# A change to a kernel

A Trainium2 kernel in Tile for eight cores. Each change is traced through the code before it is run; then its result is given, and at the end why.

## The inputs

From the reference program:

~~~python
kernel_name = 'mk_recurrent_d1_jaxref_r2_4894c2'
_drawn_inputs = setup_float32
def setup_float32(seed: int=0):
    np.random.seed(seed)
    _w = jnp.asarray
    def _L0_attn_setup():
        import jax, jax.numpy as jnp
        import numpy as np
        LN_EPS = 1e-05
        key = jax.random.key(0)
        ks = jax.random.split(key, 5)
        B, S, E, H = (4, 512, 512, 16)
        sd = E ** (-0.5)
        return {'x': jax.random.normal(ks[0], (B, S, E), jnp.float32), 'Wq': jax.random.normal(ks[1], (E, E), jnp.float32) * sd, 'Wk': jax.random.normal(ks[2], (E, E), jnp.float32) * sd, 'Wv': jax.random.normal(ks[3], (E, E), jnp.float32) * sd, 'bias_table': jax.random.normal(ks[4], (2 * S - 1, H), jnp.float32) * 0.02, 'ln_gamma': jnp.ones((E,), jnp.float32), 'ln_beta': jnp.zeros((E,), jnp.float32)}
    _L0_attn_in = _L0_attn_setup()
    def _L0_ffn_setup():
        import jax, jax.numpy as jnp
        import numpy as np
        import math
        BETA = 0.9
        THRESHOLD = 1.0
        NUM_STEPS = 5
        ALPHA = 2.0
        @jax.custom_vjp
        def spike_fn(u):
            return (u > 0).astype(u.dtype)
        def _spike_fwd(u):
            return (spike_fn(u), u)
        def _spike_bwd(u, g):
            s = jnp.pi / 2.0 * ALPHA * u
            return (g * (ALPHA / 2.0) / (1.0 + s * s),)
        spike_fn.defvjp(_spike_fwd, _spike_bwd)
        key = jax.random.key(0)
        k1, k2, k3 = jax.random.split(key, 3)
        n_embd = 512
        x = jax.random.normal(k1, (4, 1024, n_embd), dtype=jnp.float32)
        W_fc = jax.random.normal(k2, (4 * n_embd, n_embd), dtype=jnp.float32) / math.sqrt(n_embd)
        W_proj = jax.random.normal(k3, (n_embd, 4 * n_embd), dtype=jnp.float32) / math.sqrt(4 * n_embd)
        return {'x': x, 'W_fc': W_fc, 'W_proj': W_proj}
    _L0_ffn_in = _L0_ffn_setup()
    _d = {'L0_attn_x': _L0_attn_in['x'], 'L0_attn_Wq': _L0_attn_in['Wq'], 'L0_attn_Wk': _L0_attn_in['Wk'], 'L0_attn_Wv': _L0_attn_in['Wv'], 'L0_attn_bias_table': _L0_attn_in['bias_table'], 'L0_attn_ln_gamma': _L0_attn_in['ln_gamma'], 'L0_attn_ln_beta': _L0_attn_in['ln_beta'], 'L0_ffn_W_fc': _L0_ffn_in['W_fc'], 'L0_ffn_W_proj': _L0_ffn_in['W_proj']}
    _x0 = _d['L0_attn_x']
    _d['L0_attn_x'] = jax.random.normal(jax.random.fold_in(jax.random.key(0), 1), (8, 1024, 512), dtype=_x0.dtype)
    del _x0
    return _d
def setup_float32(seed=0):
    import zlib
    import numpy as np
    out = dict(_drawn_inputs(seed))
    spreads = {'L0_attn_ln_gamma': (1.0, 0.2), 'L0_attn_ln_beta': (0.0, 0.1)}
    factors = {'L0_attn_Wq': 6.036, 'L0_attn_Wk': 5.863}
    for name, (base, spread) in spreads.items():
        noise = np.random.default_rng([zlib.crc32(name.encode()), seed]).standard_normal(out[name].shape)
        drawn = base * np.exp(spread * noise) if base else spread * noise
        out[name] = jnp.asarray(drawn.astype(out[name].dtype))
    for name, factor in factors.items():
        out[name] = (out[name] * factor).astype(out[name].dtype)
    return out
def setup_inputs():
    return {k: jnp.asarray(v).astype(jnp.bfloat16) for k, v in setup_float32(0).items()}
~~~

## The kernel

This version passes the check below.

~~~python
import contextlib
import numpy as np
import concourse.bass as bass
import concourse.tile as tile
from concourse import mybir
from concourse.masks import make_identity
BF = mybir.dt.bfloat16
F32 = mybir.dt.float32
I32 = mybir.dt.int32
U16 = mybir.dt.uint16
AF = mybir.ActivationFunctionType
ALU = mybir.AluOpType
PSUM = bass.MemoryType.PSUM
DRAM = bass.MemoryType.DRAM
S, E, H, D, F = 1024, 512, 16, 32, 2048
NB, EK, FT = 8, 4, 16
SCALE = E ** -0.5
LN_EPS = 1e-5
SHIFT = 4.0
SUM_LO, SUM_HI = 1e-30, 1e30
XW = 1152
TABW = 1280
MESH = ("core_a", "core_b", "hbm")
def input_shard_spec():
    return {
        "L0_attn_x": (MESH, None, None),
        "L0_attn_Wq": (("core_a", "core_b"), "hbm"),
        "L0_attn_Wk": (("core_a", "core_b"), "hbm"),
        "L0_attn_Wv": (("core_a", "core_b"), "hbm"),
        "L0_ffn_W_fc": (MESH, None),
        "L0_ffn_W_proj": (None, MESH),
    }
def _spike_count(y):
    mem = np.float32(0.0)
    count = 0
    for _ in range(5):
        reset = np.float32(1.0) if mem - np.float32(1.0) > 0 else np.float32(0.0)
        mem = np.float32(np.float32(np.float32(0.9) * mem) + y) - reset
        count += int(mem - np.float32(1.0) > 0)
    return count
def _spike_thresholds():
    found = []
    for k in range(1, 6):
        lo, hi = np.float32(0.0), np.float32(2.0)
        while np.nextafter(lo, hi) < hi:
            mid = np.float32((lo + hi) / np.float32(2.0))
            if _spike_count(mid) >= k:
                hi = mid
            else:
                lo = mid
        found.append(float(lo))
    return found
def kernel(tc, ins, outs):
    nc = tc.nc
    out = outs[0]
    x_in = ins["L0_attn_x"]
    groups = [list(range(8))]
    thresholds = _spike_thresholds()
    levels = [(k / 5.0) / (1.0 + np.exp(-k / 5.0)) for k in range(1, 6)]
    with contextlib.ExitStack() as stack:
        pool = lambda name, bufs, **kw: stack.enter_context(tc.tile_pool(name=name, bufs=bufs, **kw))
        const = pool("const", 1)
        small = pool("small", 8)
        work = pool("work", 2)
        ppool = pool("p", 26)
        xtoep = pool("xtoep", 2)
        gat = pool("gat", 2)
        dram = pool("dram", 1, space=DRAM)
        sc_pool = pool("sc", 3, space=PSUM)
        misc_pool = pool("misc", 2, space=PSUM)
        def misc(shape, dt=F32):
            return misc_pool.tile(shape, dt, name="misc", tag="misc")
        x_sb = const.tile([128, NB, E], BF, name="x_sb")
        wsh = ppool.tile([128, 3, 256], BF, name="wsh", tag="p")
        for i, nm in enumerate("kqv"):
            nc.scalar.dma_start(out=wsh[:, i, :], in_=ins["L0_attn_W" + nm][:, :])
        for t in range(NB):
            nc.sync.dma_start(out=x_sb[:, t, :], in_=x_in[0, t * 128:(t + 1) * 128, :])
        tab = work.tile([128, 8, H], BF, name="tab", tag="tab", bufs=1)
        rows = 2 * 512 - 1
        nc.scalar.dma_start(out=tab[:, 0:7, :], in_=ins["L0_attn_bias_table"][0:896, :].rearrange("(a p) h -> p a h", p=128))
        nc.scalar.dma_start(out=tab[0:127, 7, :], in_=ins["L0_attn_bias_table"][896:rows, :])
        fsh = ppool.tile([128, 2, 512], BF, name="fsh", tag="p")
        nc.scalar.dma_start(out=fsh[:], in_=ins["L0_ffn_W_fc"][:, :].rearrange("(i p) c -> p i c", p=128))
        psh = ppool.tile([128, 4, 256], BF, name="psh", tag="p")
        nc.scalar.dma_start(out=psh[:], in_=ins["L0_ffn_W_proj"][:, :].rearrange("(a p) c -> p a c", p=128))
        gamma = const.tile([128, E], BF, name="gamma")
        beta = const.tile([128, E], BF, name="beta")
        for t, nm in ((gamma, "gamma"), (beta, "beta")):
            nc.scalar.dma_start(out=t[:], in_=ins["L0_attn_ln_" + nm][:].unsqueeze(0).broadcast_to([128, E]))
        ident = const.tile([128, 128], BF, name="ident")
        make_identity(nc, ident[:])
        flip = const.tile([128, 128], BF, name="flip")
        nc.vector.tensor_copy(flip[:], ident[:, ::-1])
        negone = const.tile([128, 128], BF, name="negone")
        nc.vector.memset(negone[:], -1.0 / D)
        blk = const.tile([128, 128], BF, name="blk")
        nc.vector.memset(blk[:], 0.0)
        for j in range(4):
            nc.vector.memset(blk[32 * j:32 * j + 32, 32 * j:32 * j + 32], 1.0)
        nexpo = const.tile([128, 1], F32, name="nexpo")
        nc.gpsimd.memset(nexpo[:], -0.5)
        onecol = const.tile([128, 1], BF, name="onecol")
        nc.vector.memset(onecol[:], 1.0)
        def gather(dst, src):
            with tc.collective(replica_groups=groups, shared_outs=[dst[:]], sems=1) as cc:
                (recv,) = cc.sems
                inc = cc.remote_dma_broadcast_einops(dst[:], src, remote_sem=recv, repeat="R p f -> S p R f")
                cc.wait_inc(recv, inc, acquire=[dst[:]])
        wq_all = gat.tile([128, 8, 768], BF, name="wq_all", tag="big")
        wmine = ppool.tile([128, 3, 2, 128], BF, name="wmine", tag="p")
        ps = misc([128, 3, 2, 128], BF)
        for i in range(3):
            for j in range(2):
                nc.tensor.transpose(ps[:, i, j, :], wsh[:, i, j * 128:(j + 1) * 128], ident[:])
        nc.vector.tensor_copy(wmine[:], ps[:])
        gather(wq_all, wmine[:].rearrange("p i j c -> p (i j c)"))
        wview = wq_all[:].rearrange("p (a b) (i j c) -> p a b i j c", b=2, i=3, j=2)
        def wqkv(nm, g, e):
            return wview[:, g, e // 2, "kqv".index(nm), e % 2, :]
        xnT = const.tile([128, EK, S], BF, name="xnT")
        xnR = [ppool.tile([128, 2, 512], BF, name="xnR", tag="p") for _ in range(EK)]
        def norm_stats(src):
            st = small.tile([128, 6], F32, name="st", tag="st")
            nc.vector.bn_stats(st[:], src)
            mv = small.tile([128, 2], F32, name="mv", tag="mv")
            nc.vector.bn_aggr(mv[:], st[:])
            rstd = small.tile([128, 1], F32, name="rstd", tag="rstd")
            nc.gpsimd.tensor_scalar(rstd[:], mv[:, 1:2], LN_EPS, None, op0=ALU.add)
            nc.gpsimd.tensor_tensor(rstd[:], rstd[:], nexpo[:], op=ALU.pow)
            return mv, rstd
        for t in range(NB):
            mv, rstd = norm_stats(x_sb[:, t, :])
            xn = work.tile([128, E], BF, name="xn", tag="xn")
            nc.vector.tensor_scalar(xn[:], x_sb[:, t, :], mv[:, 0:1], rstd[:], op0=ALU.subtract, op1=ALU.mult)
            ps = sc_pool.tile([128, EK, 128], F32, name="xr", tag="sc")
            for e in range(EK):
                nc.tensor.matmul(ps[:, e, :], xn[:, e * 128:(e + 1) * 128], flip[:], start=e == 0, stop=e == EK - 1)
            for e in range(EK):
                nc.scalar.copy(xnR[e][:, t // 4, (t % 4) * 128:(t % 4 + 1) * 128], ps[:, e, :])
            ps = misc([128, EK, 128], BF)
            for e in range(EK):
                nc.tensor.transpose(ps[:, e, :], xn[:, e * 128:(e + 1) * 128], ident[:])
            nc.scalar.copy(xnT[:, :, t * 128:(t + 1) * 128], ps[:])
        kT = const.tile([128, 4, S], BF, name="kT")
        qT = const.tile([128, 4, S], BF, name="qT")
        kvar = const.tile([128, 4], F32, name="kvar")
        SH = {}
        def proj_k(g):
            yield 2.1
            for c in range(2):
                ps = misc([128, 512])
                for e in range(EK):
                    nc.tensor.matmul(ps[:], wqkv("k", g, e), xnR[e][:, c, :], start=e == 0, stop=e == EK - 1)
                nc.vector.tensor_copy(kT[:, g, c * 512:(c + 1) * 512], ps[:])
            junk = ppool.tile([128, S], BF, name="ksq", tag="p")
            ss = small.tile([128, 1], F32, name="ss", tag="ss")
            nc.vector.scalar_tensor_tensor(junk[:], kT[:, g, :], 1.0, kT[:, g, :], op0=ALU.mult, op1=ALU.mult, accum_out=ss[:])
            ssb = small.tile([128, 1], BF, name="ssb", tag="ssb")
            nc.vector.tensor_copy(ssb[:], ss[:])
            yield 0.1
            ps = misc([128, 1])
            nc.tensor.matmul(ps[:], blk[:], ssb[:], start=True, stop=True)
            nc.vector.tensor_scalar(kvar[:, g:g + 1], ps[:], SHIFT * SHIFT / (D * S), None, op0=ALU.mult)
        def proj_q(g, hf):
            yield 1.05
            cols = slice(hf * 512, hf * 512 + 512)
            ps = misc([128, 512])
            for e in range(EK):
                nc.tensor.matmul(ps[:], wqkv("q", g, e), xnT[:, e, cols], start=e == 0, stop=e == EK - 1)
            nc.vector.tensor_copy(qT[:, g, cols], ps[:])
            qsq = work.tile([128, 512], BF, name="qsq", tag="qsq")
            nc.vector.tensor_tensor(qsq[:], qT[:, g, cols], qT[:, g, cols], op=ALU.mult)
            yield 0.27
            ps2 = misc([128, 512])
            nc.tensor.matmul(ps2[:], blk[:], qsq[:], start=True, stop=True)
            sh = work.tile([128, 512], U16, name="shift", tag="shift", bufs=5)
            SH[(g, hf)] = sh[:].bitcast(BF)
            msq = work.tile([128, 512], BF, name="msq", tag="msq", bufs=1)
            nc.vector.tensor_scalar(msq[:], ps2[:], kvar[:, g:g + 1], None, op0=ALU.mult)
            half = work.tile([128, 512], U16, name="half", tag="half", bufs=1)
            nc.vector.tensor_scalar(half[:], msq[:].bitcast(U16), 1, None, op0=ALU.logical_shift_right)
            nc.vector.tensor_scalar(sh[:], half[:], float(0x1FBD), None, op0=ALU.add)
        V1 = const.tile([128, NB, H, 34], BF, name="V1")
        nc.gpsimd.memset(V1[:, :, :, 32:33], 1.0)
        def proj_v(tb):
            yield 1.05
            ps = misc([128, 512])
            for e in range(EK):
                nc.tensor.matmul(ps[:].rearrange("p (a c) -> p a c", a=4), xnR[e][:, tb // 4, (tb % 4) * 128:(tb % 4 + 1) * 128],
                                 wview[:, :, e // 2, 2, e % 2, :], start=e == 0, stop=e == EK - 1)
            nc.vector.tensor_copy(V1[:, tb, :, 0:32], ps[:].rearrange("p (h d) -> p h d", d=32))
        VP = []
        def prefix_v():
            yield 0.0
            Vp = gat.tile([128, NB - 1, E], BF, name="Vp", tag="big")
            VP.append(Vp)
            acc = ppool.tile([128, E], F32, name="vacc", tag="p")
            for i in range(7):
                v = V1[:, i, :, 0:32]
                av = acc[:].rearrange("p (h d) -> p h d", d=32)
                if i == 0:
                    nc.gpsimd.tensor_copy(av, v)
                else:
                    nc.gpsimd.tensor_tensor(av, av, v, op=ALU.add)
                nc.gpsimd.tensor_copy(Vp[:, i, :], acc[:])
        tabd = dram.tile([H, TABW], BF, name="tabd")
        def table():
            ps = misc([128, 8, 128], BF)
            for a in range(8):
                n = 128 if a < 7 else 127
                nc.tensor.transpose(ps[0:H, a, 0:n], tab[0:n, a, :], ident[0:n, 0:n])
            tabT = work.tile([H, TABW], BF, name="tabT", tag="tabT", bufs=1)
            flat = ps[0:H].rearrange("p a c -> p (a c)")
            nc.vector.tensor_copy(tabT[:, 0:rows], flat[:, 0:rows])
            nc.vector.tensor_copy(tabT[:, rows:TABW], flat[:, rows - 1:rows].broadcast_to([H, TABW - rows]))
            nc.sync.dma_start(out=tabd[:], in_=tabT[:])
        wfcT = const.tile([128, 8, EK * 256], BF, name="wfcT")
        wpT = const.tile([128, 8, 2 * E], BF, name="wpT")
        def share_fc():
            mine = ppool.tile([128, EK, 2, 128], BF, name="fmine", tag="p")
            for i in range(2):
                ps = misc([128, EK, 128], BF)
                for e in range(EK):
                    nc.tensor.transpose(ps[:, e, :], fsh[:, i, e * 128:(e + 1) * 128], ident[:])
                nc.vector.tensor_copy(mine[:, :, i, :], ps[:])
            gather(wfcT, mine[:].rearrange("p e i c -> p (e i c)"))
        def share_proj():
            mine = ppool.tile([128, 2, 4, 128], BF, name="pmine", tag="p")
            for i in range(2):
                ps = misc([128, 4, 128], BF)
                for a in range(4):
                    nc.tensor.transpose(ps[:, a, :], psh[:, a, i * 128:(i + 1) * 128], ident[:])
                nc.vector.tensor_copy(mine[:, i, :, :], ps[:])
            gather(wpT, mine[:].rearrange("p i a c -> p (i a c)"))
        o_bias = const.tile([128, NB, E], BF, name="o_bias")
        o_sb = const.tile([128, NB, E], BF, name="o_sb")
        started = set()
        def half_heads(t, pr, hf):
            return t[:, hf * 4:hf * 4 + 4, pr * 64:pr * 64 + 64]
        def bias_pair(pr):
            ps = None
            for jj in range(2):
                h = pr * 2 + jj
                xt = xtoep.tile([128, XW], BF, name="xt", tag="xt")
                src = bass.AP(tabd.tensor, tabd.offset + h * TABW, [[1, 128], [1, XW]])
                nc.sync.dma_start(out=xt[:], in_=src)
                yield 0.9
                if jj == 0:
                    ps = misc([128, NB, 2, 32])
                for dd in range(0, -8, -1):
                    nb = NB + dd
                    nc.tensor.matmul(ps[:, 0:nb, jj, :], xt[:, (dd + 7) * 128:(dd + 8) * 128], V1[:, -dd:NB, h, 0:32],
                                     start=dd == 0, stop=False)
                nc.tensor.matmul(ps[:, 1:NB, jj, :], xt[:, 1024:1152], VP[0][:, :, h * 32:h * 32 + 32], start=False, stop=True)
            nc.vector.tensor_copy(o_bias[:, :, pr * 64:pr * 64 + 64], ps[:].rearrange("p s j d -> p s (j d)"))
            started.add(pr)
            for hf in range(2):
                if (pr, hf) in started:
                    ov = half_heads(o_sb, pr, hf)
                    nc.gpsimd.tensor_tensor(ov, ov, half_heads(o_bias, pr, hf), op=ALU.add)
        P = {}
        def burst(u, tb):
            hf, g = divmod(u, 4)
            pp = [ppool.tile([128, 2, 512], BF, name="p", tag="p") for _ in range(2)]
            P[(u, tb)] = pp
            sc = [sc_pool.tile([128, 2, 512], F32, name="sc", tag="sc") for _ in range(2)]
            for j in range(4):
                r = slice(32 * j, 32 * j + 32)
                nc.tensor.matmul(sc[j // 2][:, j % 2, :], kT[r, g, tb * 128:(tb + 1) * 128], qT[r, g, hf * 512:hf * 512 + 512],
                                 start=True, stop=False, tile_position=(32 * j, 0))
            for j in range(4):
                r = slice(32 * j, 32 * j + 32)
                nc.tensor.matmul(sc[j // 2][:, j % 2, :], negone[r, :], SH[(g, hf)][r, :],
                                 start=False, stop=True, tile_position=(32 * j, 0))
            for i in range(2):
                nc.scalar.activation(pp[i][:], sc[i][:], AF.Exp, scale=SCALE)
        rsum = const.tile([128, 2, H, 4], F32, name="rsum")
        def pv(u, i):
            hf, g = divmod(u, 4)
            pr = g * 2 + i
            ps = None
            for jj in range(2):
                yield 0.85
                if jj == 0:
                    ps = misc([128, 2, 4, 33])
                for sb in range(4):
                    for tb in range(NB):
                        nc.tensor.matmul(ps[:, jj, sb, :], P[(u, tb)][i][:, jj, sb * 128:(sb + 1) * 128], V1[:, tb, 2 * pr + jj, 0:33],
                                         start=tb == 0, stop=tb == NB - 1)
            rs = rsum[:, hf, 2 * pr:2 * pr + 2, :]
            nc.vector.tensor_copy(rs, ps[:, :, :, 32])
            rcp = small.tile([128, 2, 4], F32, name="rcp", tag="rcp")
            nc.vector.reciprocal(rcp[:], rs)
            rb = rcp[:].unsqueeze(3).broadcast_to([128, 2, 4, 32])
            ov = half_heads(o_sb, pr, hf).rearrange("p s (j d) -> p j s d", j=2)
            if pr in started:
                bv = half_heads(o_bias, pr, hf).rearrange("p s (j d) -> p j s d", j=2)
                tmp = work.tile([128, 2, 4, 32], F32, name="tmp", tag="tmp")
                nc.vector.tensor_tensor(tmp[:], ps[:, :, :, 0:32], rb, op=ALU.mult)
                nc.gpsimd.tensor_tensor(ov, bv, tmp[:], op=ALU.add)
            else:
                nc.vector.tensor_tensor(ov, ps[:, :, :, 0:32], rb, op=ALU.mult)
            started.add((pr, hf))
        hT = {}
        def fc(hf, ft, late=False):
            yield 1.05
            if ft % 2 == 0:
                hT[(hf, ft // 2)] = ppool.tile([128, 2, 512], BF, name="hT", tag="p")
            ps = misc([128, 512])
            for e in range(EK):
                nc.tensor.matmul(ps[:], wfcT[:, ft // 2, e * 256 + (ft % 2) * 128:e * 256 + (ft % 2) * 128 + 128],
                                 xnT[:, e, hf * 512:hf * 512 + 512], start=e == 0, stop=e == EK - 1)
            u = work.tile([128, 512], BF, name="u", tag="u")
            dst = hT[(hf, ft // 2)][:, ft % 2, :]
            if late:
                nc.scalar.activation(u[:], ps[:], AF.Relu)
                eng = nc.vector if ft % 2 else nc.gpsimd
                eng.tensor_tensor(dst, u[:], u[:], op=ALU.mult)
            else:
                nc.vector.tensor_scalar(u[:], ps[:], 0.0, None, op0=ALU.max)
                nc.gpsimd.tensor_tensor(dst, u[:], u[:], op=ALU.mult)
        G = {}
        def proj(hf, tt):
            ps = misc([128, 512])
            for ft in range(FT):
                nc.tensor.matmul(ps[:], hT[(hf, ft // 2)][:, ft % 2, tt * 128:(tt + 1) * 128],
                                 wpT[:, ft // 2, (ft % 2) * E:(ft % 2 + 1) * E], start=ft == 0, stop=ft == FT - 1)
            y = ppool.tile([128, 512], F32, name="y", tag="p")
            nc.scalar.copy(y[:], ps[:])
            gt = work.tile([128, E], BF, name="g", tag="g", bufs=4)
            G[hf * 4 + tt] = gt
            nc.vector.tensor_scalar(gt[:], y[:], thresholds[0], float(levels[0]), op0=ALU.is_gt, op1=ALU.mult)
            for k in range(1, 5):
                lv = work.tile([128, 512], BF, name="lv", tag="lv")
                nc.vector.tensor_scalar(lv[:], y[:], thresholds[k], float(levels[k]), op0=ALU.is_gt, op1=ALU.mult)
                nc.vector.tensor_tensor(gt[:], gt[:], lv[:], op=ALU.max)
        def normed(sb):
            mv, rstd = norm_stats(o_sb[:, sb, :])
            z = work.tile([128, E], BF, name="z", tag="z", bufs=3)
            nc.vector.tensor_scalar(z[:], o_sb[:, sb, :], mv[:, 0:1], rstd[:], op0=ALU.subtract, op1=ALU.mult)
            nc.vector.tensor_tensor(z[:], z[:], gamma[:], op=ALU.mult)
            nc.vector.tensor_tensor(z[:], z[:], beta[:], op=ALU.add)
            return z
        def finish(sb, z):
            fin = gat.tile([128, E], BF, name="fin", tag="fin")
            every = gat.tile([128, 8, E], BF, name="every", tag="big")
            nc.vector.tensor_tensor(z[:], z[:], G[sb][:], op=ALU.mult)
            nc.vector.tensor_tensor(fin[:], z[:], x_sb[:, sb, :], op=ALU.add)
            gather(every, fin[:])
            nc.sync.dma_start(out=out[:, sb * 128:(sb + 1) * 128, :].rearrange("r p e -> p r e"), in_=every[:])
        def check_sums():
            ok = work.tile([128, 128], F32, name="ok", tag="ok", bufs=1)
            rs = rsum[:].rearrange("p a h s -> p (a h s)")
            nc.vector.tensor_scalar(ok[:], rs, SUM_LO, None, op0=ALU.is_ge)
            nc.vector.scalar_tensor_tensor(ok[:], rs, SUM_HI, ok[:], op0=ALU.is_le, op1=ALU.mult)
            low = small.tile([128, 1], BF, name="low", tag="low", bufs=1)
            nc.vector.tensor_reduce(low[:], ok[:], axis=mybir.AxisListType.X, op=ALU.min)
            ps = misc([1, 1])
            nc.tensor.matmul(ps[:], low[:], onecol[:], start=True, stop=True)
            flag = small.tile([1, 1], I32, name="flag", tag="flag", bufs=1)
            nc.vector.tensor_copy(flag[:], ps[:])
            return flag
        def true_max_attention():
            with tc.For_i(0, NB, 1) as sb:
                qs = work.tile([128, 4, 128], BF, name="qs", tag="qsq")
                nc.vector.tensor_copy(qs[:], qT[:, :, bass.ds(sb * 128, 128)])
                slots = [ppool.tile([128, 2, 512], BF, name="slow_p", tag="p") for _ in range(4)]
                for h in range(H):
                    g, j = divmod(h, 4)
                    r = slice(32 * j, 32 * j + 32)
                    sc = sc_pool.tile([128, 2, 512], F32, name="sc", tag="sc")
                    for c in range(2):
                        nc.tensor.matmul(sc[:, c, :], qs[r, g, :], kT[r, g, c * 512:(c + 1) * 512],
                                         start=True, stop=True, tile_position=(32 * j, 0))
                    mx = small.tile([128, 1], F32, name="mx", tag="mx")
                    nc.vector.tensor_reduce(mx[:], sc[:].rearrange("p a c -> p (a c)"), axis=mybir.AxisListType.X, op=ALU.max)
                    nc.vector.tensor_scalar(mx[:], mx[:], -SCALE, None, op0=ALU.mult)
                    p, pT = slots[h % 2], slots[2 + h % 2]
                    nc.scalar.activation(p[:], sc[:], AF.Exp, scale=SCALE, bias=mx[:])
                    for c in range(2):
                        ps = misc([128, 4, 128], BF)
                        for i in range(4):
                            nc.tensor.transpose(ps[:, i, :], p[:, c, i * 128:(i + 1) * 128], ident[:])
                        nc.vector.tensor_copy(pT[:, c, :], ps[:].rearrange("p i c -> p (i c)"))
                    ps = misc([128, 33])
                    for tb in range(NB):
                        nc.tensor.matmul(ps[:], pT[:, tb // 4, (tb % 4) * 128:(tb % 4 + 1) * 128], V1[:, tb, h, 0:33],
                                         start=tb == 0, stop=tb == NB - 1)
                    rc = small.tile([128, 1], F32, name="rc", tag="rc")
                    nc.vector.reciprocal(rc[:], ps[:, 32:33])
                    sl = (slice(None), bass.ds(sb, 1), slice(h * 32, h * 32 + 32))
                    nc.vector.scalar_tensor_tensor(o_sb[sl].rearrange("p s d -> p (s d)"), ps[:, 0:32], rc[:],
                                                   o_bias[sl].rearrange("p s d -> p (s d)"), op0=ALU.mult, op1=ALU.add)
        from collections import deque
        def run(gen):
            for _ in gen:
                pass
        class Filler:
            def __init__(self):
                self.items = deque()
                self.cost = None
                self.gen = None
            def add(self, gen, front=False):
                (self.items.appendleft if front else self.items.append)(gen)
            def spend(self, credit):
                while True:
                    if self.gen is None:
                        if not self.items:
                            return 0.0
                        self.gen = self.items.popleft()
                        self.cost = next(self.gen, None)
                    if self.cost is not None and credit < self.cost * 0.6:
                        return credit
                    if self.cost is not None:
                        credit -= self.cost
                        self.cost = next(self.gen, None)
                    if self.cost is None:
                        self.gen = None
        def weave(*gens):
            live = list(gens)
            pending = [next(g, None) for g in live]
            while any(p is not None for p in pending):
                for i, g in enumerate(live):
                    if pending[i] is not None:
                        yield pending[i]
                        pending[i] = next(g, None)
        table()
        share_fc()
        share_proj()
        order = tc.manual_schedule(engines={mybir.EngineType.PE})
        order.__enter__()
        run(weave(proj_k(0), proj_q(0, 0), proj_v(0), proj_v(1), proj_v(2)))
        fill = Filler()
        for tb in range(3, NB):
            fill.add(proj_v(tb))
        fill.add(weave(proj_k(1), proj_q(1, 0)))
        fill.add(prefix_v())
        fill.add(weave(proj_k(2), proj_q(2, 0)))
        fill.add(weave(proj_k(3), proj_q(3, 0), fc(0, 0), fc(0, 1)))
        def seq(*gens):
            for g in gens:
                yield from g
        for pr in range(8):
            fill.add(bias_pair(pr))
            if pr % 2 == 0:
                fill.add(weave(proj_q(pr // 2, 1), seq(fc(0, 2 + pr), fc(0, 3 + pr))))
        for ft in range(10, FT):
            fill.add(fc(0, ft))
        credit = 0.0
        for u in range(8):
            for tb in range(NB):
                burst(u, tb)
                if tb == 0:
                    attn = seq(pv(u - 1, 0), pv(u - 1, 1)) if u else iter(())
                    left = next(attn, None)
                    steps = 2
                else:
                    steps = 1
                credit += 1.3
                while left is not None and steps:
                    credit -= left
                    left = next(attn, None)
                    steps -= 1
                credit = fill.spend(credit)
        fill.spend(1e9)
        run(pv(7, 0))
        run(pv(7, 1))
        flag = check_sums()
        proj(0, 0)
        order.__exit__(None, None, None)
        good = nc.values_load(flag[0:1, 0:1], min_val=0, max_val=128)
        with tc.If(good < 128):
            true_max_attention()
        z = normed(0)
        for sb in range(NB):
            if sb:
                z = normed(sb)
                if sb == 4:
                    for ft in range(FT):
                        run(fc(1, ft, late=True))
                proj(sb // 4, sb % 4)
            finish(sb, z)
~~~

## The check

Each version is built for the chip and then run in the instruction-level simulator with its race detector on. The run must end, and the outputs must be finite and agree with the reference within bounds. A version can fail by a data race, a semaphore race, a deadlock, NaN or inf, wrong values, a read of memory that it has not written, or a refusal by the build. The simulator fills memory that was never written with NaN and refuses most reads of bytes that still belong to an earlier tile. Tile gives a tile its slot at its first write; tiles of one tag take their slots in the order in which the code first writes them, while other ready work may be reordered; a deadlock over slots is found when the kernel is built. The race detector takes semaphore waits and drains, with what follows from them, as order. Queue order serves between TensorE's matmuls and transposes, except in the row-tile case below; on another engine it does not order a compute instruction's write after an earlier compute instruction's read, whatever the distance. It also counts as data races, when nothing orders them, two engines on one PSUM bank and 32-partition quadrant, reads included; two matmuls from different row tiles of one tiling mode into one bank and quadrant; and two Pool instructions in which different Q7 cores both read or both write the same 16 partitions, the cores being counted from each operand's start partition. A wait on an engine's compute instruction covers its earlier compute instructions. Most reads of SBUF or PSUM bytes last written under another tensor's name are refused, padding included.

## Change 1, to the kernel above

~~~diff
--- before.py
+++ after.py
@@ -1,4 +1,5 @@
 import contextlib
+from collections import deque
 import numpy as np
 import concourse.bass as bass
 import concourse.tile as tile
@@ -74,32 +75,33 @@
         wsh = ppool.tile([128, 3, 256], BF, name="wsh", tag="p")
         for i, nm in enumerate("kqv"):
             nc.scalar.dma_start(out=wsh[:, i, :], in_=ins["L0_attn_W" + nm][:, :])
-        for t in range(NB):
-            nc.sync.dma_start(out=x_sb[:, t, :], in_=x_in[0, t * 128:(t + 1) * 128, :])
+        for t in range(0, NB, 2):
+            nc.sync.dma_start(out=x_sb[:, t:t + 2, :], in_=x_in[0, t * 128:(t + 2) * 128, :].rearrange("(a p) c -> p a c", p=128))
         tab = work.tile([128, 8, H], BF, name="tab", tag="tab", bufs=1)
         rows = 2 * 512 - 1
-        nc.scalar.dma_start(out=tab[:, 0:7, :], in_=ins["L0_attn_bias_table"][0:896, :].rearrange("(a p) h -> p a h", p=128))
-        nc.scalar.dma_start(out=tab[0:127, 7, :], in_=ins["L0_attn_bias_table"][896:rows, :])
+        nc.sync.dma_start(out=tab[:, 0:7, :], in_=ins["L0_attn_bias_table"][0:896, :].rearrange("(a p) h -> p a h", p=128))
+        nc.sync.dma_start(out=tab[0:127, 7, :], in_=ins["L0_attn_bias_table"][896:rows, :])
         fsh = ppool.tile([128, 2, 512], BF, name="fsh", tag="p")
-        nc.scalar.dma_start(out=fsh[:], in_=ins["L0_ffn_W_fc"][:, :].rearrange("(i p) c -> p i c", p=128))
+        nc.sync.dma_start(out=fsh[:], in_=ins["L0_ffn_W_fc"][:, :].rearrange("(i p) c -> p i c", p=128))
         psh = ppool.tile([128, 4, 256], BF, name="psh", tag="p")
-        nc.scalar.dma_start(out=psh[:], in_=ins["L0_ffn_W_proj"][:, :].rearrange("(a p) c -> p a c", p=128))
+        nc.sync.dma_start(out=psh[:], in_=ins["L0_ffn_W_proj"][:, :].rearrange("(a p) c -> p a c", p=128))
         gamma = const.tile([128, E], BF, name="gamma")
         beta = const.tile([128, E], BF, name="beta")
         for t, nm in ((gamma, "gamma"), (beta, "beta")):
-            nc.scalar.dma_start(out=t[:], in_=ins["L0_attn_ln_" + nm][:].unsqueeze(0).broadcast_to([128, E]))
+            nc.sync.dma_start(out=t[:], in_=ins["L0_attn_ln_" + nm][:].unsqueeze(0).broadcast_to([128, E]))
+        head = tc.manual_schedule(engines={mybir.EngineType.PE, mybir.EngineType.DVE, mybir.EngineType.Pool, mybir.EngineType.Activation})
+        head.__enter__()
         ident = const.tile([128, 128], BF, name="ident")
         make_identity(nc, ident[:])
+        nexpo = const.tile([128, 1], F32, name="nexpo")
+        nc.gpsimd.memset(nexpo[:], -0.5)
         flip = const.tile([128, 128], BF, name="flip")
-        nc.vector.tensor_copy(flip[:], ident[:, ::-1])
         negone = const.tile([128, 128], BF, name="negone")
         nc.vector.memset(negone[:], -1.0 / D)
         blk = const.tile([128, 128], BF, name="blk")
         nc.vector.memset(blk[:], 0.0)
         for j in range(4):
             nc.vector.memset(blk[32 * j:32 * j + 32, 32 * j:32 * j + 32], 1.0)
-        nexpo = const.tile([128, 1], F32, name="nexpo")
-        nc.gpsimd.memset(nexpo[:], -0.5)
         onecol = const.tile([128, 1], BF, name="onecol")
         nc.vector.memset(onecol[:], 1.0)
         def gather(dst, src):
@@ -113,45 +115,54 @@
         for i in range(3):
             for j in range(2):
                 nc.tensor.transpose(ps[:, i, j, :], wsh[:, i, j * 128:(j + 1) * 128], ident[:])
-        nc.vector.tensor_copy(wmine[:], ps[:])
+        nc.scalar.copy(wmine[:], ps[:])
         gather(wq_all, wmine[:].rearrange("p i j c -> p (i j c)"))
         wview = wq_all[:].rearrange("p (a b) (i j c) -> p a b i j c", b=2, i=3, j=2)
         def wqkv(nm, g, e):
             return wview[:, g, e // 2, "kqv".index(nm), e % 2, :]
         xnT = const.tile([128, EK, S], BF, name="xnT")
-        xnR = [ppool.tile([128, 2, 512], BF, name="xnR", tag="p") for _ in range(EK)]
+        o_bias = const.tile([128, NB, E], BF, name="o_bias")
+        xnR = o_bias[:].rearrange("p (e a) c -> p e (a c)", e=EK)
         def norm_stats(src):
             st = small.tile([128, 6], F32, name="st", tag="st")
             nc.vector.bn_stats(st[:], src)
             mv = small.tile([128, 2], F32, name="mv", tag="mv")
             nc.vector.bn_aggr(mv[:], st[:])
             rstd = small.tile([128, 1], F32, name="rstd", tag="rstd")
-            nc.gpsimd.tensor_scalar(rstd[:], mv[:, 1:2], LN_EPS, None, op0=ALU.add)
+            nc.vector.tensor_scalar(rstd[:], mv[:, 1:2], LN_EPS, None, op0=ALU.add)
             nc.gpsimd.tensor_tensor(rstd[:], rstd[:], nexpo[:], op=ALU.pow)
             return mv, rstd
-        for t in range(NB):
-            mv, rstd = norm_stats(x_sb[:, t, :])
+        def norm_in(t, mv, rstd):
             xn = work.tile([128, E], BF, name="xn", tag="xn")
             nc.vector.tensor_scalar(xn[:], x_sb[:, t, :], mv[:, 0:1], rstd[:], op0=ALU.subtract, op1=ALU.mult)
+            cols = slice(t * 128, t * 128 + 128)
             ps = sc_pool.tile([128, EK, 128], F32, name="xr", tag="sc")
             for e in range(EK):
                 nc.tensor.matmul(ps[:, e, :], xn[:, e * 128:(e + 1) * 128], flip[:], start=e == 0, stop=e == EK - 1)
-            for e in range(EK):
-                nc.scalar.copy(xnR[e][:, t // 4, (t % 4) * 128:(t % 4 + 1) * 128], ps[:, e, :])
+            nc.scalar.copy(xnR[:, :, cols], ps[:])
             ps = misc([128, EK, 128], BF)
             for e in range(EK):
                 nc.tensor.transpose(ps[:, e, :], xn[:, e * 128:(e + 1) * 128], ident[:])
-            nc.scalar.copy(xnT[:, :, t * 128:(t + 1) * 128], ps[:])
+            nc.scalar.copy(xnT[:, :, cols], ps[:])
+        stats = [norm_stats(x_sb[:, 0, :])]
+        nc.vector.tensor_copy(flip[:], ident[:, ::-1])
+        for t in range(1, NB):
+            stats.append(norm_stats(x_sb[:, t, :]))
+            norm_in(t - 1, *stats[t - 1])
+        norm_in(NB - 1, *stats[NB - 1])
+        head.__exit__(None, None, None)
+        order = tc.manual_schedule(engines={mybir.EngineType.PE})
+        order.__enter__()
         kT = const.tile([128, 4, S], BF, name="kT")
         qT = const.tile([128, 4, S], BF, name="qT")
         kvar = const.tile([128, 4], F32, name="kvar")
         SH = {}
         def proj_k(g):
-            yield 2.1
             for c in range(2):
+                yield 1.05
                 ps = misc([128, 512])
                 for e in range(EK):
-                    nc.tensor.matmul(ps[:], wqkv("k", g, e), xnR[e][:, c, :], start=e == 0, stop=e == EK - 1)
+                    nc.tensor.matmul(ps[:], wqkv("k", g, e), xnR[:, e, c * 512:(c + 1) * 512], start=e == 0, stop=e == EK - 1)
                 nc.vector.tensor_copy(kT[:, g, c * 512:(c + 1) * 512], ps[:])
             junk = ppool.tile([128, S], BF, name="ksq", tag="p")
             ss = small.tile([128, 1], F32, name="ss", tag="ss")
@@ -163,6 +174,7 @@
             nc.tensor.matmul(ps[:], blk[:], ssb[:], start=True, stop=True)
             nc.vector.tensor_scalar(kvar[:, g:g + 1], ps[:], SHIFT * SHIFT / (D * S), None, op0=ALU.mult)
         def proj_q(g, hf):
+            yield 0.0
             yield 1.05
             cols = slice(hf * 512, hf * 512 + 512)
             ps = misc([128, 512])
@@ -187,7 +199,7 @@
             yield 1.05
             ps = misc([128, 512])
             for e in range(EK):
-                nc.tensor.matmul(ps[:].rearrange("p (a c) -> p a c", a=4), xnR[e][:, tb // 4, (tb % 4) * 128:(tb % 4 + 1) * 128],
+                nc.tensor.matmul(ps[:].rearrange("p (a c) -> p a c", a=4), xnR[:, e, tb * 128:(tb + 1) * 128],
                                  wview[:, :, e // 2, 2, e % 2, :], start=e == 0, stop=e == EK - 1)
             nc.vector.tensor_copy(V1[:, tb, :, 0:32], ps[:].rearrange("p (h d) -> p h d", d=32))
         VP = []
@@ -233,7 +245,6 @@
                     nc.tensor.transpose(ps[:, a, :], psh[:, a, i * 128:(i + 1) * 128], ident[:])
                 nc.vector.tensor_copy(mine[:, i, :, :], ps[:])
             gather(wpT, mine[:].rearrange("p i a c -> p (i a c)"))
-        o_bias = const.tile([128, NB, E], BF, name="o_bias")
         o_sb = const.tile([128, NB, E], BF, name="o_sb")
         started = set()
         def half_heads(t, pr, hf):
@@ -322,80 +333,96 @@
                 nc.gpsimd.tensor_tensor(dst, u[:], u[:], op=ALU.mult)
         G = {}
         def proj(hf, tt):
-            ps = misc([128, 512])
+            ps = None
             for ft in range(FT):
+                if ft % 4 == 0:
+                    yield 1.05
+                if ps is None:
+                    ps = misc([128, 512])
                 nc.tensor.matmul(ps[:], hT[(hf, ft // 2)][:, ft % 2, tt * 128:(tt + 1) * 128],
                                  wpT[:, ft // 2, (ft % 2) * E:(ft % 2 + 1) * E], start=ft == 0, stop=ft == FT - 1)
             y = ppool.tile([128, 512], F32, name="y", tag="p")
             nc.scalar.copy(y[:], ps[:])
-            gt = work.tile([128, E], BF, name="g", tag="g", bufs=4)
+            gt = work.tile([128, E], BF, name="g", tag="g", bufs=3)
             G[hf * 4 + tt] = gt
             nc.vector.tensor_scalar(gt[:], y[:], thresholds[0], float(levels[0]), op0=ALU.is_gt, op1=ALU.mult)
             for k in range(1, 5):
                 lv = work.tile([128, 512], BF, name="lv", tag="lv")
                 nc.vector.tensor_scalar(lv[:], y[:], thresholds[k], float(levels[k]), op0=ALU.is_gt, op1=ALU.mult)
                 nc.vector.tensor_tensor(gt[:], gt[:], lv[:], op=ALU.max)
-        def normed(sb):
+            if hf == 0:
+                waiting.append(tt)
+                finish_waiting()
+        def finish(sb):
             mv, rstd = norm_stats(o_sb[:, sb, :])
-            z = work.tile([128, E], BF, name="z", tag="z", bufs=3)
+            z = work.tile([128, E], BF, name="z", tag="z")
             nc.vector.tensor_scalar(z[:], o_sb[:, sb, :], mv[:, 0:1], rstd[:], op0=ALU.subtract, op1=ALU.mult)
             nc.vector.tensor_tensor(z[:], z[:], gamma[:], op=ALU.mult)
             nc.vector.tensor_tensor(z[:], z[:], beta[:], op=ALU.add)
-            return z
-        def finish(sb, z):
             fin = gat.tile([128, E], BF, name="fin", tag="fin")
             every = gat.tile([128, 8, E], BF, name="every", tag="big")
             nc.vector.tensor_tensor(z[:], z[:], G[sb][:], op=ALU.mult)
             nc.vector.tensor_tensor(fin[:], z[:], x_sb[:, sb, :], op=ALU.add)
             gather(every, fin[:])
             nc.sync.dma_start(out=out[:, sb * 128:(sb + 1) * 128, :].rearrange("r p e -> p r e"), in_=every[:])
-        def check_sums():
-            ok = work.tile([128, 128], F32, name="ok", tag="ok", bufs=1)
-            rs = rsum[:].rearrange("p a h s -> p (a h s)")
+        def check_sums(hf):
+            ok = work.tile([128, 64], F32, name="ok", tag="ok", bufs=1)
+            rs = rsum[:, hf].rearrange("p h s -> p (h s)")
             nc.vector.tensor_scalar(ok[:], rs, SUM_LO, None, op0=ALU.is_ge)
             nc.vector.scalar_tensor_tensor(ok[:], rs, SUM_HI, ok[:], op0=ALU.is_le, op1=ALU.mult)
             low = small.tile([128, 1], BF, name="low", tag="low", bufs=1)
             nc.vector.tensor_reduce(low[:], ok[:], axis=mybir.AxisListType.X, op=ALU.min)
+            return low
+        def read_check(low):
             ps = misc([1, 1])
             nc.tensor.matmul(ps[:], low[:], onecol[:], start=True, stop=True)
-            flag = small.tile([1, 1], I32, name="flag", tag="flag", bufs=1)
+            flag = small.tile([1, 1], I32, name="flag", tag="flag", bufs=2)
             nc.vector.tensor_copy(flag[:], ps[:])
             return flag
-        def true_max_attention():
-            with tc.For_i(0, NB, 1) as sb:
-                qs = work.tile([128, 4, 128], BF, name="qs", tag="qsq")
-                nc.vector.tensor_copy(qs[:], qT[:, :, bass.ds(sb * 128, 128)])
-                slots = [ppool.tile([128, 2, 512], BF, name="slow_p", tag="p") for _ in range(4)]
+        def fall_back(flag, hf):
+            good = nc.values_load(flag[0:1, 0:1], min_val=0, max_val=128)
+            with tc.If(good < 128, preferred_fallthrough_block=False):
+                true_max_attention(hf)
+        def true_max_attention(hf):
+            with tc.For_i(hf * 4, hf * 4 + 4, 1) as sb:
+                slow = gat.tile([128, 3, 1024], BF, name="slow", tag="big")
+                qs = slow[:, 2, 0:512].rearrange("p (g c) -> p g c", g=4)
+                p, pT = (slow[:, i, :].rearrange("p (a c) -> p a c", a=2) for i in range(2))
+                sc = sc_pool.tile([128, 2, 512], F32, name="sc", tag="sc")
+                aux = sc_pool.tile([128, 1024], F32, name="aux", tag="sc")
+                ps_slow = aux[:, 0:256].bitcast(BF).rearrange("p (i c) -> p i c", i=4)
+                acc_slow = aux[:, 512:545]
+                nc.vector.tensor_copy(qs, qT[:, :, bass.ds(sb * 128, 128)])
                 for h in range(H):
                     g, j = divmod(h, 4)
                     r = slice(32 * j, 32 * j + 32)
-                    sc = sc_pool.tile([128, 2, 512], F32, name="sc", tag="sc")
                     for c in range(2):
                         nc.tensor.matmul(sc[:, c, :], qs[r, g, :], kT[r, g, c * 512:(c + 1) * 512],
                                          start=True, stop=True, tile_position=(32 * j, 0))
-                    mx = small.tile([128, 1], F32, name="mx", tag="mx")
+                    mx = small.tile([128, 1], F32, name="mx", tag="mx", bufs=1)
                     nc.vector.tensor_reduce(mx[:], sc[:].rearrange("p a c -> p (a c)"), axis=mybir.AxisListType.X, op=ALU.max)
                     nc.vector.tensor_scalar(mx[:], mx[:], -SCALE, None, op0=ALU.mult)
-                    p, pT = slots[h % 2], slots[2 + h % 2]
-                    nc.scalar.activation(p[:], sc[:], AF.Exp, scale=SCALE, bias=mx[:])
+                    nc.scalar.activation(p, sc[:], AF.Exp, scale=SCALE, bias=mx[:])
                     for c in range(2):
-                        ps = misc([128, 4, 128], BF)
                         for i in range(4):
-                            nc.tensor.transpose(ps[:, i, :], p[:, c, i * 128:(i + 1) * 128], ident[:])
-                        nc.vector.tensor_copy(pT[:, c, :], ps[:].rearrange("p i c -> p (i c)"))
-                    ps = misc([128, 33])
+                            nc.tensor.transpose(ps_slow[:, i, :], p[:, c, i * 128:(i + 1) * 128], ident[:])
+                        nc.vector.tensor_copy(pT[:, c, :], ps_slow.rearrange("p i c -> p (i c)"))
                     for tb in range(NB):
-                        nc.tensor.matmul(ps[:], pT[:, tb // 4, (tb % 4) * 128:(tb % 4 + 1) * 128], V1[:, tb, h, 0:33],
+                        nc.tensor.matmul(acc_slow, pT[:, tb // 4, (tb % 4) * 128:(tb % 4 + 1) * 128], V1[:, tb, h, 0:33],
                                          start=tb == 0, stop=tb == NB - 1)
-                    rc = small.tile([128, 1], F32, name="rc", tag="rc")
-                    nc.vector.reciprocal(rc[:], ps[:, 32:33])
+                    rc = small.tile([128, 1], F32, name="rc", tag="rc", bufs=1)
+                    nc.vector.reciprocal(rc[:], acc_slow[:, 32:33])
                     sl = (slice(None), bass.ds(sb, 1), slice(h * 32, h * 32 + 32))
-                    nc.vector.scalar_tensor_tensor(o_sb[sl].rearrange("p s d -> p (s d)"), ps[:, 0:32], rc[:],
+                    nc.vector.scalar_tensor_tensor(o_sb[sl].rearrange("p s d -> p (s d)"), acc_slow[:, 0:32], rc[:],
                                                    o_bias[sl].rearrange("p s d -> p (s d)"), op0=ALU.mult, op1=ALU.add)
-        from collections import deque
         def run(gen):
             for _ in gen:
                 pass
+        waiting = []
+        checked = []
+        def finish_waiting():
+            while checked and waiting:
+                finish(waiting.pop(0))
         class Filler:
             def __init__(self):
                 self.items = deque()
@@ -425,28 +452,43 @@
                     if pending[i] is not None:
                         yield pending[i]
                         pending[i] = next(g, None)
+        def seq(*gens):
+            for g in gens:
+                yield from g
+        def step(gen, n=1):
+            for _ in range(n):
+                next(gen, None)
+        k0, q0 = proj_k(0), proj_q(0, 0)
+        step(k0)
+        step(q0, 2)
+        step(k0)
+        step(q0)
+        run(proj_v(0))
+        step(k0)
+        run(proj_v(1))
+        run(k0)
+        run(proj_v(2))
+        run(q0)
         table()
         share_fc()
         share_proj()
-        order = tc.manual_schedule(engines={mybir.EngineType.PE})
-        order.__enter__()
-        run(weave(proj_k(0), proj_q(0, 0), proj_v(0), proj_v(1), proj_v(2)))
         fill = Filler()
         for tb in range(3, NB):
             fill.add(proj_v(tb))
         fill.add(weave(proj_k(1), proj_q(1, 0)))
         fill.add(prefix_v())
         fill.add(weave(proj_k(2), proj_q(2, 0)))
-        fill.add(weave(proj_k(3), proj_q(3, 0), fc(0, 0), fc(0, 1)))
-        def seq(*gens):
-            for g in gens:
-                yield from g
+        fill.add(weave(proj_k(3), proj_q(3, 0)))
+        for g in range(0, 4, 2):
+            fill.add(weave(proj_q(g, 1), proj_q(g + 1, 1)))
         for pr in range(8):
             fill.add(bias_pair(pr))
-            if pr % 2 == 0:
-                fill.add(weave(proj_q(pr // 2, 1), seq(fc(0, 2 + pr), fc(0, 3 + pr))))
-        for ft in range(10, FT):
-            fill.add(fc(0, ft))
+            fill.add(fc(0, 2 * pr))
+            fill.add(fc(0, 2 * pr + 1))
+        for tt in range(4):
+            fill.add(proj(0, tt))
+        for ft in range(FT):
+            fill.add(fc(1, ft))
         credit = 0.0
         for u in range(8):
             for tb in range(NB):
@@ -457,27 +499,30 @@
                     steps = 2
                 else:
                     steps = 1
-                credit += 1.3
+                credit += 1.83
                 while left is not None and steps:
                     credit -= left
                     left = next(attn, None)
                     steps -= 1
+                if u == 4 and tb == 2:
+                    low = check_sums(0)
+                if u == 4 and tb == 3:
+                    flag = read_check(low)
                 credit = fill.spend(credit)
+                if u == 4 and tb == 4:
+                    assert all(pr in started for pr in range(8))
+                    fall_back(flag, 0)
+                    checked.append(0)
+                    finish_waiting()
         fill.spend(1e9)
         run(pv(7, 0))
         run(pv(7, 1))
-        flag = check_sums()
-        proj(0, 0)
+        low = check_sums(1)
+        run(proj(1, 0))
+        flag = read_check(low)
+        fall_back(flag, 1)
+        for tt in range(4):
+            if tt:
+                run(proj(1, tt))
+            finish(4 + tt)
         order.__exit__(None, None, None)
-        good = nc.values_load(flag[0:1, 0:1], min_val=0, max_val=128)
-        with tc.If(good < 128):
-            true_max_attention()
-        z = normed(0)
-        for sb in range(NB):
-            if sb:
-                z = normed(sb)
-                if sb == 4:
-                    for ft in range(FT):
-                        run(fc(1, ft, late=True))
-                proj(sb // 4, sb % 4)
-            finish(sb, z)
~~~

### Trace

1. Hunks in order.
- x loads are paired into `x_sb[:, t:t + 2, :]`; the table, fc, proj and gamma/beta loads move from the scalar queue to sync.
- A `head` manual schedule covers PE, DVE, Pool and Activation; `nexpo` moves up and the `flip` copy moves down.
- `xnR` becomes a view of `o_bias`, and its evacuation is one copy.
- `rstd` gets its epsilon on VectorE.
- The PE `order` opens earlier; `proj_k` and `proj_q` yield at other points.
- `proj` becomes a generator; `g` drops to 3 buffers, `z` to 2.
- The sum check and fallback run per half; the slow path uses `gat` tag "big" and `sc` slots.
- The fill order changes, credit is 1.83, and `finish` is called from inside the stream.

2. Loads. For t=6 the source is rows 768 to 1023, split as (a p) with a=2, onto `x_sb[:, 6:8, :]`. Shapes agree and all eight blocks are written.

3. Head order. Does an engine wait on something later in its own order? On DVE, `norm_stats(x_sb[:, 0, :])`, then the `flip` copy, then stats 1, then `norm_in(0)`, which needs Pool's pow 0. Pool reaches that after `make_identity`, the `nexpo` memset and the `wq_all` gather. PE transposes `wsh` first, ScalarE copies `wmine`, and `flip` precedes its first matmul. At most two of the eight `small` slots per tag are live. No cycle appears in the printed lines.

4. `xnR` view: `o_bias` is [128, 8, 512]; "p (e a) c -> p e (a c)" gives [128, 4, 1024], contiguous per e. Column t*128 equals the old (t//4, t%4) position. Does `bias_pair` overwrite it before its last reader? The readers are `proj_k` and `proj_v`; fill places v3..v7, k1, k2 and k3 before `bias_pair(0)`. One tile holds both uses, so Tile orders the writes after the reads. The bias output is read only for a pr already in `started`, when its columns hold bias values.

5. `kvar` order. Start sequence: `step(k0)` stops at the first yield, `step(q0, 2)` at 1.05, the next k0 step does c=0, q0 does its matmul, k0 does c=1 and stops at 0.1, `run(k0)` writes `kvar`, and `run(q0)` then reads it. In `weave(proj_k(1), proj_q(1, 0))` the rounds are c0 / 0.0, c1 / matmul, and kvar / ps2. The extra `yield 0.0` keeps the write first.

6. "shift" has 5 slots. The four hf=0 tiles and (0,1) fill them. (1,1) needs burst(0,7), (2,1) needs burst(1,7), (3,1) needs burst(2,7). Credit ends u0 at 14.64 and each later u adds 14.64 - 3.4 = 11.24. Work through the q(·,1) weaves is 5.25 + 3×3.52 + 4×1.32 = 21.09, reached near u=1, tb=5, so q(3,1) is traced before burst(2,·). Does that stall PE? `ps2` is read only by the `msq` write. q(2,1) has `half` written once q(1,1) finishes (burst(0,7), past), which frees `msq`; q(3,1) then writes `msq` and frees `ps2`. Only its `half` and `sh` wait, and no later tile needs those tags. PE continues to burst(2,7), and the wait ends.

7. Assertion at u=4, tb=4. Credit there is 14.64 + 33.72 + 5×1.83 - 3.4 = 54.1. `bias_pair(7)` ends at 21.09 + 7×3.9 + 1.8 = 50.19, and the last hf=0 fc at 52.29. The assertion holds, with `proj(0, 0)` partly run.

8. "g" has 3 slots for four waiting results. Could four `proj` complete before `checked`? Each costs 4.2, and only 1.8 is left at that point; from then on `finish_waiting` follows each `proj` at once. In the tail, `proj(1, 0)` makes G[4] and `finish(4)` precedes G[5]. Three suffice.

9. "p" has 26 slots. At burst(u,0), P of u-1 holds 16, the burst adds 2, hT holds at most 8: exactly 26. `pv(u-1,0)` completes in the two tb=0 steps and frees 8; `pv(u-1,1)` frees 8 at tb=2. After tb=7 there are 16 + 8, and y makes 25. y itself needs only DVE work and a free g slot. hT for hf=1 starts after `proj(0,3)`, the last reader of hf=0. `ksq` and `vacc` fall before hT is full. It fits, with nothing spare.

10. "misc" has 2 slots. A fill generator holds at most one across yields (`bias_pair` or `proj`), `pv(u-1,1)` one from tb=1 to tb=2. `read_check` comes at tb=3, after pv has released its own. No third request arises.

11. Check of half 0. At u=4, tb=2 the while loop has just run `pv(3,1)` jj=1, so `rsum[:, 0]` is complete: 16×4 = 64 columns, matching `ok`. `flag` has 2 slots and one `low` follows the other's reader.

12. Fallback memory. `slow` (6144 bytes) fits the 12288-byte big slot. `wq_all` is last read by q(3,1) and `Vp` by `bias_pair(7)`, both earlier. `sc` and `aux` take two of three sc slots. `ps_slow` spans 1 KiB of aux's first bank, and `acc_slow` starts at fp32 column 512, in the second.

13. Row tiles in the fallback. One `sc` now serves all heads, so head h+1 may write a bank last written by another row tile, a pair that the Trainium skill's PSUM page says software must synchronise. The Exp and `tensor_reduce` of head h read it after head h's matmul, and the next write waits for both reads; semaphores thus separate the two. `aux` transposes wait likewise on the DVE copies.

14. `finish`: `every`, `slow` and `Vp` share two big slots, and each previous holder has all its readers earlier in code. For hf=0, `finish` follows `fall_back(flag, 0)` in code, so the `o_sb` read is ordered after a conditional write. `fc(1, ·)` uses the max path, legal from PSUM on VectorE, with the square on GpSimd reading SBUF only. How `tc.If` behaves under a manual PE schedule lies in the builder.

15. Weighing. No fault was established. The riskiest new access is `bias_pair` writing `o_bias` over `xnR`, closed by the fill order that places every `proj_k` and `proj_v` first. The tightest resource is tag "p" at 26 of 26, closed by `pv(u-1,0)` completing at tb=0. What stays open is the conditional inside the PE schedule. The forecast is a pass.

Verdict before the run: it passes the check (chance of passing: 77 in 100).

### Result

The version passed the check.

## Why change 1 passed

A near version read memory that it had not written, or went out of bounds:

~~~text
concourse.bass_interp.WorkerFailure: Worker process crashed during simulation: 1 (exit code 1), 2 (exit code 1), 3 (exit code 1), 4 (exit code 1), 5 (exit code 1), 6 (exit code 1), 7 (exit code 1), 8 (exit code 1)
Worker 1 raised RuntimeError: Attempt to read data for sbuf tensor kvar_351 (id: 57) accessed memory that's uninitialized
(The other workers' errors are in this exception's `raised`, and on stderr.)
~~~

From that version to this one:

~~~diff
--- before.py
+++ after.py
@@ -175,4 +175,5 @@
             nc.vector.tensor_scalar(kvar[:, g:g + 1], ps[:], SHIFT * SHIFT / (D * S), None, op0=ALU.mult)
         def proj_q(g, hf):
+            yield 0.0
             yield 1.05
             cols = slice(hf * 512, hf * 512 + 512)
@@ -460,5 +461,5 @@
         k0, q0 = proj_k(0), proj_q(0, 0)
         step(k0)
-        step(q0)
+        step(q0, 2)
         step(k0)
         step(q0)
~~~

The change splits `proj_k` so that each half of its matmuls sits behind its own `yield 1.05`. The `kvar[:, g:g + 1]` write now comes after three yields, while `proj_q` reads `kvar` in the `msq` line. `weave` gives each generator one step per round.

With the added `yield 0.0`, the rounds in `weave(proj_k(1), proj_q(1, 0))` are: first k half beside nothing, second k half beside the q matmul, then the `kvar` write, then the `ps2` part with `msq`. The write is traced first, so Tile sees an ordinary read after a write.

The near version lacks that line and uses `step(q0)`. Its first pair is still safe, since `run(k0)` precedes `run(q0)`. In the weaves, however, `proj_q` is one step ahead: the second k half and the `msq` read share a round, and the `kvar` write comes a round later. The columns for g = 1, 2 and 3, each driven by such a weave, are then read before they are written, which matches the message naming `kvar_351` as uninitialized; the message does not name the column, and g = 1 is the first in code order. The deciding rule is that tracing order defines the dependency: a read traced before any write of its bytes has nothing to wait for.

On a chip. No chip run of this version is shown, and a pass in the simulator leaves that open.

The trace in hindsight. The forecast was right; step 5 decided it, and its rounds recount correctly. Step 9's "the burst adds 2, hT holds at most 8: exactly 26" is right for the tiles it lists but leaves out y: by the costs of step 7, `proj(0, 0)` ends at 56.49, reached at u=4, tb=6, so at `burst(5,0)` a y still live would make 27. There a burst would wait for y's VectorE readers, which do not depend on it. The pass settles the doubt in step 14 about `tc.If` inside the manual PE schedule, as far as the build and simulator go; nothing printed shows whether the arm itself ran.

To carry over. When a generator gains or loses a yield, replay every `weave` and `step` that drives it and check that each shared tile's write is still traced before its read.
